# A change to a kernel

A Trainium2 kernel in raw Bass. Each change is traced through the code before it is run; then its result is given, and at the end why.

## The inputs

From the reference program:

~~~python
kernel_name = 'mk_adaln_d1_jaxref_r4_47b42b'
~~~

The reference program's inputs, by name, type and shape:

~~~text
L0_attn_input_: float32 [4, 512, 512]
L0_attn_in_proj_w: float32 [3136, 512]
L0_attn_conv1d_weight: float32 [2048, 1, 4]
L0_attn_conv1d_bias: float32 [2048]
L0_attn_z_bias: float32 [1024]
L0_attn_D: float32 [64]
L0_attn_out_proj_w: float32 [512, 1024]
L0_ffn_weight: float32 [512, 512]
L0_ffn_bias: float32 [512]
L0_c: float32 [4, 512]
L0_wmod: float32 [512, 3072]
~~~

## The kernel

This version passes the check below. Parts that the changes do not touch are left out, as marked.

~~~python
from contextlib import ExitStack
import concourse.bass as bass
from concourse import mybir
F32 = mybir.dt.float32
F32R = mybir.dt.float32r
ALU = mybir.AluOpType
ACT = mybir.ActivationFunctionType
P = 128
NB, L, D = 4, 512, 512
DI, NG, NS, NH = 1024, 8, 64, 64
HD = DI // NH
HG = NH // NG
KC = D // P
Q = 64
NC = L // Q
GP = NG // 2
U_TOK = 2 * Q
# ... lines 18 to 27 left out
R_NEG, R_POS, R_ALL = 64, 80, 84
# ... lines 29 to 45 left out
def overlaid(nc, ctx, name, shape):
    with nc.sbuf_tensor(name, shape, F32R) as early:
        pass
    late = ctx.enter_context(nc.sbuf_tensor(name + "_place", shape, F32))
    return early, late
def adaln_kernel(nc, x, w_in, conv_w, conv_b, z_bias, d_skip, w_out, w_ffn, b_ffn, cond, w_mod, out):
    with ExitStack() as ctx:
        s = Shared()
        def sb(name, shape, dt=F32):
            return ctx.enter_context(nc.sbuf_tensor(name, shape, dt))
        s.bank = [ctx.enter_context(nc.psum_tensor(f"bank{i}", [P, 512], F32)) for i in range(6)]
        s.pair = ctx.enter_context(nc.psum_tensor("pair", [P, 2, 512], F32))
        s.bank += [s.pair[:, 0, :], s.pair[:, 1, :]]
        s.A, s.DB, s.XT, s.GB = (s.bank[4], s.bank[5], s.bank[0]), s.bank[1], s.bank[2], s.bank[3]
        s.ident = sb("ident", [P, P])
        s.mod_t = sb("mod_t", [P, 4, KC, NB])
        s.h_hi = sb("h_hi", [P, NB, KC, L], F32R)
        s.h_lo, h_place = overlaid(nc, ctx, "h_lo", [P, NB, KC, L])
# ... lines 64 to 67 left out
        s.w_lo, s.w_place = overlaid(nc, ctx, "w_lo", [P, NT, KC, P])
# ... lines 69 to 71 left out
        s.ea_d = nc.dram_tensor("ea_scratch", (NB * NH, L), F32).ap()
        s.dd_d = nc.dram_tensor("dd_scratch", (NB * NH, L), F32).ap()
        s.a_d = nc.dram_tensor("a_scratch", (2, NB * NH, L), F32).ap()
        s.cd_d = nc.dram_tensor("cd_scratch", (2, NH, 2 * NC), F32).ap()
        s.g_d = nc.dram_tensor("gate_scratch", (2, NB, D), F32).ap()
        s.w_hi, late = overlaid(nc, ctx, "w_hi", [P, NT, KC, P])
        s.ga, s.bias, s.alpha = late[:, 0:4, :, :].rearrange("p b k n -> p b (k n)"), *(
            late[:, 4 + i, :, :].rearrange("p k n -> p (k n)") for i in range(2))
        with nc.sbuf_tensor("R", [R_ALL, 2, 2, HG * Q], F32R) as s.R:
            pass
        s.gb = sb("gb", [P, NB, D])
        s.Lm = sb("Lm", [R_ALL, 2, 2, U_TOK], F32R)
# ... lines 84 to 110 left out
def early_tail(nc, s, ctx):
    def sb(name, shape, dt=F32):
        return ctx.enter_context(nc.sbuf_tensor("t_" + name, shape, dt))
    def sem(name):
        return ctx.enter_context(nc.semaphore("t_" + name))
# ... lines 116 to 134 left out
def first_part(nc, s, outer, x, w_in, conv_w, conv_b, z_bias, d_skip, cond, w_mod):
    def sem(name):
        return outer.enter_context(nc.semaphore("p_" + name))
    def kept(name, shape):
        return outer.enter_context(nc.sbuf_tensor("p_" + name, shape, F32))
    chunk_on = kept("chunk_on", [P, L])
    scT, st, mv, rstd = kept("scT", [P, KC, 32]), kept("st", [P, 16, 6]), kept("mv", [P, 16, 2]), kept("rstd", [P, 16, 2])
    half, dcol, cde = kept("half", [P, 1]), kept("dcol", [P, 1]), kept("cde", [P, 2, NC])
    grow = kept("grow", [2 * NB * KC, P])
    gs, ga = kept("gs", [P, 2, NB, KC]), kept("ga", [P, 2, NB, KC])
    with ExitStack() as ctx:
        def sb(name, shape, dt=F32):
            return ctx.enter_context(nc.sbuf_tensor("p_" + name, shape, dt))
        c4, th4, row = sb("c4", [NB, D]), sb("th4", [NB, D]), sb("row", [P, 2, D])
        wa_raw, xn2, _ = sb("wa_raw", [NH, D]), sb("xn2", [P, 2, D]), sb("pad5", [P, 4, D])
        wraw, wst = sb("wraw", [P, 2, D]), sb("wst", [P, 2, 2 * P])
        stage, hf = sb("stage", [R_ALL, 2 * HG * Q]), sb("hf", [P, 2, L])
        wm = sb("wm", [P, KC, 2 * D])
        xt, xn = sb("xt", [P, 4, D]), sb("xn", [P, 2, D])
        lstage, _ = sb("lstage", [R_ALL, 2 * U_TOK]), sb("pad2", [P, P])
        wa_hi, wa_lo, _ = sb("wa_hi", [P, KC, 3 * NH], F32R), sb("wa_lo", [P, KC, 3 * NH], F32R), sb("pad3", [P, 2, P])
# ... lines 156 to 159 left out
    konst, kcopy, zeroed = sem("konst"), sem("kcopy"), sem("zeroed")
# ... lines 161 to 163 left out
    zero_sc = sem("zero_sc")
# ... lines 165 to 168 left out
    wa_pe, wa_act, wa_dve, gpc_half = sem("wa_pe"), sem("wa_act"), sem("wa_dve"), sem("gpc_half")
# ... lines 170 to 178 left out
    start.d_scr, start.d_dd, start.h_lo, start.w_pool, start.zeroed, start.kcopy, start.we_ev = (
        d_scr, d_dd, h_lo, w_pool, zeroed, kcopy, we_ev)
    start.w_act, start.h_act, start.wt_pe, start.sec_pe, start.a_pe, start.d_gate, start.gpc_half = w_act, h_act, wt_pe, sec_pe, a_pe, d_gate, gpc_half
# ... lines 182 to 185 left out
    MOD, DTB = s.bank[6], s.bank[7]
    def hb(n):
        return s.bank[(0, 1, 2, 3, 4, 5, 0, 1, 1, 2, 3, 6, 1, 2, 3, 6)[n]]
# ... lines 189 to 209 left out
    def late_columns(sec):
        return MOD.rearrange("p (k c r) -> p c k r", k=KC, c=4)[:, sec - GA, :, 0:NB]
    def gate_columns():
        return MOD.rearrange("p (k c r) -> p c r k", k=KC, c=4)[:, 0:4:3, 0:NB, :]
    def w_bank(n):
        return s.bank[W_BANK[n // 2]][:, n % 2 * 2 * P:(n % 2 + 1) * 2 * P]
    def sync(sp):
        wmv = w_mod.rearrange("(k p) n -> p k n", p=P)
        xv = x.rearrange("b (t p) d -> (b t) p d", p=P)
        def load_x(i):
            if i >= 8:
                sp.wait_ge(ln_n, i - 7)
            sp.dma_start(x_of(i), xv[i]).then_inc(x_ready(i), 16)
        def load_early_rows(i):
            sp.dma_start(wm[:, 2 * i:2 * i + 2, :], wmv[:, 2 * i:2 * i + 2, 0:2 * D]).then_inc(d_wm[i], 16)
        def load_late_rows(k):
            sp.wait_ge(sec_pe, max(k, 1))
            sp.dma_start(wm_late[:, k % 2, :], wmv[:, k, 2 * D:6 * D]).then_inc(d_wm[k % 2], 16)
        def load_weights(t):
            if t >= 2:
                sp.wait_ge(wt_pe, 2 * (t - 2) + 2)
            first = tile_rows(0, W_TILE[t])
            sp.dma_start(wraw[:, t % 2, :], w_in[first:first + P, :]).then_inc(d_w[t % 2], 16)
        def load_small():
            cwv = conv_w.rearrange("(g p) o k -> p g (o k)", p=P)
            cbv = conv_b.rearrange("(g p o) -> p g o", p=P, o=1)
            zbv = z_bias.rearrange("(g p o) -> p g o", p=P, o=1)
            dv = d_skip.rearrange("(h o) -> h o", o=1)
            with nc.allow_non_contiguous_dma(reason="small vectors laid out by partition"):
                for t in range(4):
                    n = slice(t, 8, 2) if t < 2 else slice(4 * t, 4 * t + 4)
                    o = t * (KS + 1)
                    sp.dma_start(s.gpc[:, :, o:o + KS], cwv[:, n, :]).then_inc(d_small, 16)
                    sp.dma_start(s.gpc[:, :, o + KS:o + KS + 1], cbv[:, n, :]).then_inc(d_small, 16)
                for t in range(2):
                    sp.dma_start(s.gpc[:, :, 20 + t:21 + t], zbv[:, t:8:2, :]).then_inc(d_small, 16)
                sp.dma_start(dcol[0:64, :], dv).then_inc(d_small, 16)
                sp.dma_start(dcol[64:128, :], dv).then_inc(d_small, 16)
        sp.dma_start(c4[:, :], cond).then_inc(d_c, 16)
        for i in range(4):
            load_x(i)
        load_early_rows(0)
        load_early_rows(1)
        sp.dma_start(wa_raw[:, :], w_in[2 * DI + 2 * NG * NS:, :]).then_inc(d_wa, 16)
        for i in range(4, 8):
            load_x(i)
        load_weights(0)
        load_weights(1)
        load_small()
        for i in range(8, 14):
            load_x(i)
        load_weights(2)
        load_x(14)
        load_x(15)
        load_weights(3)
        load_late_rows(0)
        load_late_rows(1)
        load_weights(4)
        load_weights(5)
        load_late_rows(2)
        load_late_rows(3)
    def store_decays(sp, pb):
        rows2 = slice(pb * P, pb * P + P)
        hi, sums, ea = (s.chain[:, pb, i, :] for i in (2, 3, 4))
        sp.wait_ge(a_act[pb], B_HI)
        sp.dma_start(s.a_d[0, rows2, :], hi).then_inc(d_scr[pb], 16)
        sp.wait_ge(a_v[pb], A_LO)
        sp.dma_start(s.a_d[1, rows2, :], sums).then_inc(d_scr[pb], 16)
        sp.wait_ge(a_act[pb], B_CD)
        sp.dma_start(s.ea_d[rows2, :], ea).then_inc(d_scr[pb], 16)
        for q in range(2):
            with nc.allow_non_contiguous_dma(reason="a few decays per head"):
                sp.dma_start(s.cd_d[pb, :, q * NC:(q + 1) * NC], cde[64 * q:64 * q + 64, pb, :]).then_inc(d_scr[pb], 16)
        sp.wait_ge(d_scr[pb], 5 * 16)
    def store_skips(sp, pb):
        sp.wait_ge(a_skip, 2 * pb + 2)
        sp.dma_start(s.dd_d[pb * P:pb * P + P, :], s.chain[:, pb, 0, :]).then_inc(d_dd[pb], 16)
        sp.wait_ge(d_dd[pb], 16)
    def store_gates(sp):
        sp.wait_ge(gate_ready, 1)
        sp.dma_start(s.g_d.rearrange("g b (k p) -> (g b k) p", p=P), grow[:, :]).then_inc(d_gate, 16)
    def gpsimd(pool):
        pool.memset(half[:, :], -0.5).then_inc(konst, 1)
        pool.wait_ge(konst, 1)
        pool.memset(s.ident[:, :], 0.0).then_inc(konst, 1)
        pool.wait_ge(konst, 2)
# ... lines 296 to 301 stand in the diff
            pool.wait_ge(konst, 3)
            pool.affine_select(out=mrow, in_=mrow, compare_op=ALU.is_ge, fill=-BIG,
                               base=0, pattern=[[0, 2 * HG], [1, Q]], channel_multiplier=-1).then_inc(konst, 1)
            lrow = lstage[0:64, :].rearrange("p (r z) -> p r z", z=Q)
            pool.wait_ge(konst, 4)
            pool.affine_select(out=lrow, in_=lrow, compare_op=ALU.not_equal, fill=1.0,
                               base=0, pattern=[[0, 4], [-1, Q]], channel_multiplier=1).then_inc(konst, 1)
            drow = stage[64:80, :].rearrange("p (q h s) -> p q h s", q=2, h=HG)
            pool.wait_ge(konst, 5)
            pool.affine_select(out=drow, in_=drow, compare_op=ALU.not_equal, fill=-1.0,
                               base=0, pattern=[[0, 2], [-1, HG], [0, Q]], channel_multiplier=1).then_inc(konst, 1)
            pool.wait_ge(konst, 6)
            pool.affine_select(out=drow, in_=drow, compare_op=ALU.not_equal, fill=-1.0,
                               base=-HG, pattern=[[0, 2], [-1, HG], [0, Q]], channel_multiplier=1).then_inc(konst, 1)
            ones = lstage[64:R_ALL, :].rearrange("p (q c z) -> p q c z", q=2, c=2)
            even, odd = ones[:, :, 0, :], ones[:, :, 1, :]
            pool.wait_ge(konst, 7)
            pool.affine_select(out=even, in_=even, compare_op=ALU.is_ge, fill=0.0,
                               base=17, pattern=[[0, 2], [0, Q]], channel_multiplier=-1).then_inc(konst, 1)
            pool.wait_ge(konst, 8)
            pool.affine_select(out=odd, in_=odd, compare_op=ALU.is_ge, fill=0.0,
                               base=-18, pattern=[[0, 2], [0, Q]], channel_multiplier=1).then_inc(konst, 1)
        def chunk_starts():
            cmv = chunk_on[:, :].rearrange("p (c q) -> p c q", q=Q)
            pool.wait_ge(konst, 9)
            pool.affine_select(out=cmv, in_=cmv, compare_op=ALU.not_equal, fill=0.0,
                               base=0, pattern=[[0, NC], [1, Q]], channel_multiplier=0).then_inc(konst, 1)
        def low_part(n):
            b, k = n // KC, n % KC
            pool.wait_ge(h_act, n + 1)
            pool.tensor_tensor(s.h_lo[:, b, k, :], hf_of(n), s.h_hi[:, b, k, :].bitcast(F32),
                               ALU.subtract).then_inc(h_lo[0], 1)
        def roots(n):
            a, b = ROOTS[n]
            pool.wait_ge(ln_st, b)
            pool.tensor_scalar(rstd[:, a:b, 0:1], mv[:, a:b, 1:2], EPS, None, ALU.add).then_inc(ln_eps, 1)
            pool.wait_ge(ln_eps, n + 1)
            pool.tensor_tensor(rstd[:, a:b, 1:2], rstd[:, a:b, 0:1], half[:, :].unsqueeze(1).broadcast_to([P, b - a, 1]),
                               ALU.pow).then_inc(ln_rs, 1)
        def weights(n):
            t, w = W_TILE[n // 2], slice(2 * (n % 2), 2 * (n % 2) + 2)
# ... lines 343 to 351 stand in the diff
        for n in range(4):
            low_part(n)
        weights(0)
        weights(1)
        roots(3)
        low_part(4)
        low_part(6)
        for n in range(2, 8):
            weights(n)
        roots(4)
        for n in range(8, 12):
            weights(n)
        pool.wait_ge(a_v[0], A_DT)
        for n in range(8, 16):
            low_part(n)
        pool.wait_ge(t_pe, 16)
        pool.memset(s.Xp[:, :, :, :], 0.0).then_inc(zeroed, 1)
    def statistics(dve, i):
        dve.wait_ge(x_ready(i), 16 * (i // 8 + 1))
        dve.bn_stats(st[:, i, :], x_of(i)).then_inc(ln_bn, 1)
# ... lines 372 to 388 stand in the diff
        def modulation(n):
            dve.wait_ge(mod_pe, 1)
            dve.tensor_scalar(s.mod_t[:, n, :, :].rearrange("p (j i) b -> p j i b", j=2), early_columns((CA, SA)[n]),
                              1.0 - n % 2, None, ALU.add).then_inc(mod_ready, 1)
        def normalize(i):
            dve.wait_ge(ln_rs, rooted(i))
            if i >= 4:
                dve.wait_ge(t_pe, i - 3)
            dve.tensor_scalar(xn_of(i), x_of(i), mv[:, i, 0:1], rstd[:, i, 1:2],
                              ALU.subtract, ALU.mult).then_inc(ln_n, 1)
        def low_part(n):
            b, k = n // KC, n % KC
# ... lines 401 to 418 stand in the diff
        normalize(6)
        normalize(7)
        for i in range(8, 12):
            statistics(dve, i)
        normalize(8)
        low_part(5)
        low_part(7)
        normalize(9)
        normalize(10)
        normalize(11)
        statistics(dve, 12)
        statistics(dve, 13)
        dve.wait_ge(d_small, 16 * N_SMALL)
        dve.tensor_scalar(s.gpc[:, :, :], s.gpc[:, :, :], 0.5, None, ALU.mult).then_inc(gpc_half, 1)
        statistics(dve, 14)
        statistics(dve, 15)
        softplus(dve, 0)
        finish_times(dve, 0)
        sums(dve, 0)
        normalize(12)
        low_sums(dve, 0)
        for i in range(13, 16):
            normalize(i)
        convolve(0)
        convolve(1)
        silu(0)
        convolve(2)
        silu(1)
        convolve(3)
        silu(2)
        silu(3)
    def mlp_columns(dve):
        for n in (2, 3):
            dve.wait_ge(mod_pe, 2)
            dve.tensor_scalar(s.mod_t[:, n, :, :], late_columns((CB, SB)[n - 2]),
                              1.0 - n % 2, None, ALU.add).then_inc(mod_ready, 1)
    def gate_values(dve):
        dve.wait_ge(gate_abs, 1)
        dve.tensor_scalar(gs[:, :, :, :], gate_columns(), 0.0, 2.0, ALU.is_ge, ALU.mult).then_inc(gate_v, 1)
        dve.tensor_scalar(ga[:, :, :, :], ga[:, :, :, :], 0.25, None, ALU.max).then_inc(gate_v, 1)
        dve.wait_ge(gate_v, 2)
        dve.scalar_tensor_tensor(out=ga[:, :, :, :], in0=gs[:, :, :, :], scalar=-1.0, in1=ga[:, :, :, :],
                         op0=ALU.add, op1=ALU.mult).then_inc(gate_v, 1)
    def chained(dve, pb, count):
        dve.wait_ge(a_v[pb], count)
    def softplus(dve, pb):
        e, pl = s.chain[:, pb, 1, :], s.chain[:, pb, 3, :]
        dve.wait_ge(a_exp[pb], 3)
        dve.tensor_scalar(pl, e, LOG1P[-1], None, ALU.mult).then_inc(a_v[pb], 1)
        for i, c in enumerate(LOG1P[-2:4:-1]):
            chained(dve, pb, 1 + i)
            dve.scalar_tensor_tensor(out=pl, in0=pl, scalar=c, in1=e, op0=ALU.add, op1=ALU.mult).then_inc(a_v[pb], 1)
    def finish_times(dve, pb):
        dt, e, pl = (s.chain[:, pb, i, :] for i in (0, 1, 3))
        for i, c in enumerate(LOG1P[4::-1]):
            chained(dve, pb, 6 + i)
            dve.scalar_tensor_tensor(out=pl, in0=pl, scalar=c, in1=e, op0=ALU.add, op1=ALU.mult).then_inc(a_v[pb], 1)
        chained(dve, pb, 11)
        dve.tensor_tensor(dt, pl, dt, ALU.add).then_inc(a_v[pb], 1)
        chained(dve, pb, 12)
        dve.tensor_scalar(e, dt, DT_MAX, -1.0, ALU.min, ALU.mult).then_inc(a_v[pb], 1)
    def sums(dve, pb):
        end, pl = s.chain[:, pb, 1, :], s.chain[:, pb, 3, :]
        plv = pl.rearrange("p (c q) -> p c q", q=Q)
        dve.wait_ge(konst, 10)
        chained(dve, pb, A_DT)
        dve.tensor_tensor_scan(out=pl, data0=chunk_on[:, :], data1=end, initial=0.0,
                               op0=ALU.mult, op1=ALU.add).then_inc(a_v[pb], 1)
        chained(dve, pb, A_SUM)
        dve.tensor_tensor(end.rearrange("p (c q) -> p c q", q=Q), plv[:, :, Q - 1:Q].broadcast_to([P, NC, Q]), plv,
                          ALU.subtract).then_inc(a_v[pb], 1)
    def low_sums(dve, pb):
        hi, pl = s.chain[:, pb, 2, :], s.chain[:, pb, 3, :]
        dve.wait_ge(a_act[pb], B_CD)
        dve.tensor_tensor(pl, pl, hi, ALU.subtract).then_inc(a_v[pb], 1)
    def skips(dve, pb):
        dt = s.chain[:, pb, 0, :]
        dve.reciprocal(dt, dt).then_inc(a_skip, 1)
        dve.wait_ge(a_skip, 2 * pb + 1)
        dve.tensor_scalar(dt, dt, dcol[:, 0:1], None, ALU.mult).then_inc(a_skip, 1)
    def decays(act, pb):
        end, hi, pl, ea = (s.chain[:, pb, i, :] for i in (1, 2, 3, 4))
        act.wait_ge(a_v[pb], A_END)
        act.activation(hi.bitcast(F32R), pl, ACT.Copy).then_inc(a_act[pb], 1)
        act.activation(ea, pl, ACT.Exp).then_inc(a_act[pb], 1)
        act.activation(cde[:, pb, :], pl.rearrange("p (c q) -> p c q", q=Q)[:, :, Q - 1], ACT.Exp).then_inc(a_act[pb], 1)
        act.activation(end, end, ACT.Exp).then_inc(a_act[pb], 1)
    def end_copy(act, pb):
        act.wait_ge(we_pe, pb + 1)
        for i in range(UPS):
            act.activation(s.wend[:, :, 2 * pb:2 * pb + 2, i, :],
                           s.XT[:, i * P:(i + 1) * P].rearrange("p (q g h) -> p g q h", q=2, g=GP),
                           ACT.Copy).then_inc(we_ev, 1)
    def softplus_inputs(act, pb):
        act.wait_ge(a_pe, pb + 1)
        act.activation(s.chain[:, pb, 0, :], DTB[:, :], ACT.Relu).then_inc(a_exp[pb], 1)
        act.activation(s.chain[:, pb, 1, :], DTB[:, :], ACT.Abs).then_inc(a_exp[pb], 1)
        act.wait_ge(a_exp[pb], 2)
        act.activation(s.chain[:, pb, 1, :], s.chain[:, pb, 1, :], ACT.Exp, scale=-1.0).then_inc(a_exp[pb], 1)
    def scalar(act, linear, tanh):
        act.wait_ge(d_c, 16)
        act.activation(th4[:, :], c4[:, :], ACT.Tanh, scale=0.5).then_inc(cond_step, 1)
        def make_h(n):
            b, k = n // KC, n % KC
            act.wait_ge(mod_ready, 2)
            act.wait_ge(t_pe, 4 * b + 4)
            scale, bias = s.mod_t[:, 0, k, b:b + 1], s.mod_t[:, 1, k, b:b + 1]
            act.activation(s.h_hi[:, b, k, :], hb(n)[:, :], ACT.Identity, scale=scale, bias=bias)
            if n >= 4:
                wait_low(act, n - 4)
            act.activation(hf_of(n), hb(n)[:, :], ACT.Identity, scale=scale, bias=bias).then_inc(h_act, 1)
        def weights(n):
            t, hh = W_TILE[n // 2], n % 2
            act.wait_ge(wt_pe, n // 2 * 2 + 2)
            act.activation(s.w_hi[:, t, 2 * hh:2 * hh + 2, :],
                           w_bank(n).rearrange("p (k r) -> p k r", k=2), ACT.Copy)
            if n >= 2:
                act.wait_ge(w_pool, n - 1)
            act.activation(wst[:, hh, :], w_bank(n), ACT.Copy).then_inc(w_act, 1)
        def copy_rows(late):
# ... lines 539 to 551 stand in the diff
        weights(1)
        for n in range(4, 8):
            make_h(n)
        for n in range(2, 8):
            weights(n)
        softplus_inputs(act, 0)
        weights(8)
        weights(9)
        act.wait_ge(gpc_half, 2)
        linear(0)
        weights(10)
        weights(11)
        make_h(8)
        make_h(9)
        make_h(10)
# ... lines 567 to 572 stand in the diff
        make_h(13)
        tanh(0)
        make_h(14)
        make_h(15)
        tanh(1)
        linear(3)
        tanh(2)
        end_copy(act, 0)
        tanh(3)
    def gate_sizes(act):
        act.wait_ge(mod_ready, 4)
        act.activation(ga[:, :, :, :], gate_columns(), ACT.Abs).then_inc(gate_abs, 1)
    def gate_rows(act):
        softplus_inputs(act, 1)
        act.wait_ge(gate_pe, 1)
        act.activation(grow[:, :], MOD[0:2 * NB * KC, 0:P], ACT.Copy).then_inc(gate_ready, 1)
    def end_turn(pe, pb):
        pe.wait_ge(a_act[pb], B_WE)
        for i in range(UPS):
            ins = pe.transpose(s.XT[:, i * P:(i + 1) * P], s.chain[:, pb, 1, i * P:(i + 1) * P], s.ident[:, :])
        ins.then_inc(we_pe, 1)
    def turn_rows(pe, late):
        pe.wait_ge(sec_cp, 1 + late)
        dst = MOD if late else MODA
        for k in range(KC if late else 2):
            ins = pe.transpose(dst[:, k * P:(k + 1) * P], row[:, late, k * P:(k + 1) * P], s.ident[:, :])
        ins.then_inc(mod_pe, 1)
    def dt_inputs(pe, pb, q):
        wait_low(pe, 4 * (2 * pb + q) + 3)
        if (pb, q) == (1, 0):
            pe.wait_ge(sec_cp, 2)
        first = 64 - 64 * q
        for k in range(KC):
            for n, (wt, h) in enumerate(((wa_hi, s.h_hi), (wa_hi, s.h_lo), (wa_lo, s.h_hi))):
                ins = pe.matmul(DTB[:, :], wt[:, k, first:first + P], h[:, 2 * pb + q, k, :],
                                start=(q == 0 and k == 0 and n == 0), stop=(q == 1 and k == KC - 1 and n == 2))
        if q == 1:
            ins.then_inc(a_pe, 1)
    def turn_sections(pe):
        pe.wait_ge(h_act, 16)
        turn_rows(pe, 1)
    def gate_turn(pe):
        pe.wait_ge(gate_v, 3)
        pe.transpose(MOD[0:2 * NB * KC, 0:P], ga[:, :, :, :].rearrange("p g b k -> p (g b k)"), s.ident[:, :]).then_inc(gate_pe, 1)
        pe.wait_ge(gate_ready, 1)
        pe.wait_ge(a_exp[1], 2)
    def tensor(pe, project):
        pe.wait_ge(cond_step, 2)
        pe.wait_ge(konst, 3)
        for k in range(KC):
            ins = pe.transpose(MOD[:, k * NB:(k + 1) * NB], c4[:, k * P:(k + 1) * P], s.ident[0:NB, 0:NB])
        ins.then_inc(cond_step, 1)
        def early_sections():
            for k in range(KC):
                if k % 2 == 0:
                    pe.wait_ge(d_wm[k // 2], 16)
                for j in range(4):
                    ins = pe.matmul(DTB[32 * j:32 * j + 32, 0:2 * P], scT[:, k, :], wm[:, k, j * 2 * P:(j + 1) * 2 * P],
                                    start=(k == 0), stop=(k == KC - 1))
            ins.then_inc(sec_pe, 1)
        def late_sections(k):
            pe.wait_ge(d_wm[k % 2], 16 * (k // 2 + 2))
            if k == 0:
                pe.wait_ge(w_act, 10)
            for j in range(4):
                ins = pe.matmul(DTB[32 * j:32 * j + 32, :], scT[:, k, :], wm_late[:, k % 2, j * D:(j + 1) * D],
                                start=(k == 0), stop=(k == KC - 1))
            ins.then_inc(sec_pe, 1)
        def turn(i):
            b = i // 4
            pe.wait_ge(ln_n, i + 1)
            if i == 4:
                pe.wait_ge(wa_dve, 1)
            if i == 8:
                pe.wait_ge(h_act, 8)
                pe.wait_ge(w_act, 4)
            if i == 12:
                pe.wait_ge(h_act, 12)
            for k in range(KC):
                n = 4 * b + k
                if i == 4 and k >= 2:
                    pe.wait_ge(h_act, n - 5)
                ins = pe.transpose(hb(n)[:, (i % 4) * P:(i % 4 + 1) * P], xn_of(i)[:, k * P:(k + 1) * P], s.ident[:, :])
            ins.then_inc(t_pe, 1)
        def weights(n):
            t, hh = n // 2, n % 2
            pe.wait_ge(d_w[t % 2], 16 * (t // 2 + 1))
            if n == 0:
                pe.wait_ge(mod_ready, 2)
            if n == 2:
                pe.wait_ge(h_act, 3)
            if n == 4:
                pe.wait_ge(h_act, 7)
            if n == 6:
                pe.wait_ge(h_act, 6)
            if n == 8:
                pe.wait_ge(a_exp[0], 2)
            if n == 10:
                pe.wait_ge(w_act, 6)
            for k in range(2):
                ins = pe.transpose(w_bank(n)[:, k * P:(k + 1) * P],
# ... lines 674 to 688 stand in the diff
        turn(4)
        turn(5)
        weights(2)
        weights(3)
        turn(6)
        turn(7)
        dt_inputs(pe, 0, 0)
        weights(4)
        weights(5)
        weights(6)
        weights(7)
        dt_inputs(pe, 0, 1)
        project(0, 0)
        project(0, 1)
        weights(8)
        weights(9)
        weights(10)
        weights(11)
        for i in range(8, 12):
            turn(i)
        late_sections(0)
        project(1, 0)
        project(1, 1)
        late_sections(1)
        project(2, 0)
        project(2, 1)
        late_sections(2)
        late_sections(3)
        for i in range(12, 16):
            turn(i)
        dt_inputs(pe, 1, 0)
        project(3, 0)
        project(3, 1)
        pe.wait_ge(h_act, 14)
        end_turn(pe, 0)
    start.sync, start.tensor, start.scalar, start.vector, start.gpsimd = sync, tensor, scalar, vector, gpsimd
    start.store_decays, start.store_skips, start.store_gates = store_decays, store_skips, store_gates
    start.softplus, start.finish_times, start.sums, start.low_sums, start.skips = softplus, finish_times, sums, low_sums, skips
    start.decays, start.end_copy, start.end_turn = decays, end_copy, end_turn
    start.gate_turn, start.gate_rows, start.gate_values, start.wait_low = gate_turn, gate_rows, gate_values, wait_low
    start.turn_sections, start.dt_inputs, start.gate_sizes, start.mlp_columns = turn_sections, dt_inputs, gate_sizes, mlp_columns
    start.weights_ready = lambda t: 2 * W_TILE.index(t) + 2
    return start
def tile_order():
    pre = [(0, 0), (0, 1), (0, 2), (0, 3)]
    places = [(1, 0), (1, 1), (1, 2)]
    for n in range(STEPS - 1):
        places += [(n + 1, 3), (n, 5), (n + 2, 0), (n, 4), (n + 2, 1), (n + 2, 2)]
    places += [(STEPS - 1, 5), (STEPS - 1, 4)]
    order, at, end = list(pre), {}, {}
    for p, (n, t) in enumerate(places):
        if n >= STEPS:
            continue
        for part in range(2):
            half = 2 * p + part
            slot = 4 * (half // 3) + 1 + half % 3
            at[slot] = (len(order), part)
        end[len(order)] = slot
        order.append((n, t))
    return order, at, end
TILES, PART_AT, TILE_END = tile_order()
TILE_NO = {nt: k for k, nt in enumerate(TILES)}
CONVS = [sum(t < 4 for _, t in TILES[:k]) for k in range(len(TILES) + 1)]
CONV_LAG = {0: 1, 1: 2, 2: 1, 3: 2}
TANH_LAG = {0: 3, 1: 4, 2: 3, 3: 4, 4: 2, 5: 2}
SILU_LAG = {0: 4, 1: 4, 2: 4, 3: 5, 4: 2, 5: 3}
def due(slot, lag):
    return [k for k, end in TILE_END.items() if TILES[k][1] in lag and end + lag[TILES[k][1]] == slot + 8]
W_ORDER = [0, 1, 2, 3, 5, 4]
W_AT = {16 + 15: 0, 32: 1, 35: 2, 36: 3, 39: 4, 40: 5, 43: 6, 44: 7, 59: 8, 60: 9, 63: 10, 64: 11}
NWP, NWO, NWF = 12 * (GP - 1), 16, 8
OUT_UNIT = 50
def piece_at(slot):
    gp, r = slot // 64, slot % 64
    if r == 0 and gp > 0:
        return (gp - 1) * 12 + 11
    if r in W_AT and gp < GP - 1:
        return gp * 12 + W_AT[r]
    j = (slot - 4 * OUT_UNIT - 3) // 4 * 2 + (slot % 4 == 0)
    if slot >= 4 * OUT_UNIT + 3 and slot % 4 in (3, 0) and j < NWO + NWF:
# ... lines 769 to 773 left out
def main_part(nc, s, outer, start, x, w_in, w_out, w_ffn, b_ffn):
    with ExitStack() as ctx:
        def sb(name, shape, dt=F32):
            return ctx.enter_context(nc.sbuf_tensor("m_" + name, shape, dt))
        def sem(name):
            return outer.enter_context(nc.semaphore("m_" + name))
# ... lines 780 to 836 left out
        def sync(sp, tail):
# ... lines 838 to 846 left out
            def load_decays(u):
                gp, b = u // (NB * UPS), u // UPS % NB
                for c in range(2):
                    first = R_POS + 2 * c
                    sp.dma_start(s.R[first:first + 2, u % 2, :, :].bitcast(F32).rearrange("r q (h s) -> r (q h) s", s=Q),
                                 a_v[:, b, gp, :, chunk(u, c)]).then_inc(rl_ready[u % 2], 16)
                for r in range(2):
                    first = R_NEG + HG * r
                    sp.dma_start(s.Lm[first:first + HG, u % 2, :, :].bitcast(F32),
# ... lines 856 to 891 left out
            sp.wait_ge(start.kcopy, 4)
# ... lines 893 to 951 left out
        def tensor(pe, tail):
# ... lines 953 to 969 left out
            def decay(u, q):
# ... lines 971 to 973 left out
                pe.matmul(DB[:, :], s.Lm[:, u % 2, q, :], s.R[:, u % 2, q, :], start=True, stop=True).then_inc(d_done, 1)
# ... lines 975 to 1095 left out
        def scalar(act, tail):
# ... lines 1097 to 1113 left out
            def spread(u):
# ... lines 1115 to 1118 left out
                act.activation(out, XT[:, 0:2 * P].rearrange("p (j e d) -> p j e d", e=2, d=HD), ACT.Copy).then_inc(xp_done, 1)
            def copy_b(u):
                act.wait_ge(bt_done, u + 1)
                wait(act, st_done, u)
                act.activation(BTs[:, :], GB[:, 0:P], ACT.Copy).then_inc(bt_read, 1)
            def weights(i):
# ... lines 1125 to 1127 left out
                if i >= NWP + NWO:
                    act.wait_ge(in_done, TILE_NO[LAST - 1, 4] + 1)
                    act.activation(s.sign[:, 2 * half:2 * half + 2, rows_of(i)], turned, ACT.Copy, scale=2.0, bias=-1.0).then_inc(w_copied, 1)
# ... lines 1131 to 1134 left out
                act.activation(high_of(i), turned, ACT.Copy)
                act.activation(wst[:, half, :], XT[:, 0:256], ACT.Copy).then_inc(w_copied, 1)
# ... lines 1137 to 1172 left out
            act.activation(s.alpha, XT[:, :], ACT.Copy).then_inc(s.al_done, 1)
# ... lines 1174 to 1285 left out
        def gpsimd(pool, tail):
            def weigh(u):
# ... lines 1288 to 1290 left out
                if u == 0:
                    pool.wait_ge(start.kcopy, 4)
# ... lines 1293 to 1323 left out
            def split(i):
# ... lines 1325 to 1327 left out
                pool.tensor_tensor(low_of(i), wst[:, i % 2, :].rearrange("p (k r) -> p k r", k=2),
                                   high_of(i).bitcast(F32), ALU.subtract).then_inc(w_lo_done, 1)
# ... lines 1330 to 1369 left out
def tail_part(nc, s, ctx, main, x, out):
    def sb(name, shape, dt=F32):
        return ctx.enter_context(nc.sbuf_tensor("t_" + name, shape, dt))
    def sem(name):
        return ctx.enter_context(nc.semaphore("t_" + name))
    KI, TT = DI // P, L // P
    hf, h_hi = sb("hf", [P, 2, KC, P]), sb("h_hi", [P, 2, KC, P], F32R)
    h_lo = sb("h_lo", [P, 2, KC, P], F32R)
# ... lines 1378 to 1386 left out
    konst, gb_read, scaled = sem("konst"), sem("gb_read"), sem("scaled")
# ... lines 1388 to 1431 left out
    def high_y(act, st):
        act.wait_ge(s.d_y[st.b], st.gp * 16 + 16)
        wait(act, op_done, st.n(1, -1))
        act.activation(y_hi[:, st.b % 2, :, :], yt_v(st.b), ACT.Copy).then_inc(yhi_done, 1)
    def scalar(act):
        def normalize(st):
# ... lines 1438 to 1441 left out
            act.activation(rstd[:, st.b % 2, 2:3], down[:, st.b % 2:st.b % 2 + 1], ACT.Copy,
# ... lines 1443 to 1449 left out
        def step(st):
# ... lines 1451 to 1460 left out
            if is_last(st):
                for k in range(KC):
# ... lines 1463 to 1465 left out
            for k in range(KC):
                ins = modulated(st, k, h_hi)
            ins.then_inc(hhi_done, 1)
            for k in range(KC):
# ... lines 1470 to 1477 left out
    def low_y(pool, st):
        pool.wait_ge(yhi_done, st.n(1, 1))
        pool.tensor_tensor(y_lo[:, st.b % 2, :, :], yt_v(st.b), y_hi[:, st.b % 2, :, :].bitcast(F32),
                           ALU.subtract).then_inc(ylo_done, 1)
    def gpsimd(pool):
# ... lines 1483 to 1504 left out
        pool.memset(half[:, :], -0.5).then_inc(konst, 1)
        pool.wait_ge(konst, 1)
# ... lines 1507 to 1531 left out
    def vector(dve):
# ... lines 1533 to 1536 left out
        def split(st):
# ... lines 1538 to 1542 left out
            dve.tensor_tensor(h_lo[:, st.b % 2, :, :], hf[:, st.b % 2, :, :], h_hi[:, st.b % 2, :, :].bitcast(F32),
                              ALU.subtract).then_inc(hlo_done, 1)
# ... lines 1545 to 1557 left out
        def split_last(st):
            wait(dve, ffn_done, st.n(1, -1))
            for k in range(KC):
                dve.wait_ge(hhi_done, st.n(1, 1) + k)
                dve.wait_ge(hf_done, st.n(1, 1) + k)
                dve.tensor_tensor(h_lo[:, st.b % 2, k, :], hf[:, st.b % 2, k, :], h_hi[:, st.b % 2, k, :].bitcast(F32),
                                  ALU.subtract).then_inc(hlo_done, 1)
# ... lines 1565 to 1600 left out
    def tensor(pe):
        def turn(st):
            i = st.b % 2
            pe.wait_ge(xn_done, st.n(1, 1))
            wait(pe, hf_done, st.n(1, -1))
            if st.n(1, 0) == 0:
                pe.wait_ge(main.silu_done, len(TILES))
            if st.n(1, 0) == 1:
                pe.wait_ge(main.exp_done, 2 * NU)
            for k in range(KC):
                ins = pe.transpose(TB[i][:, k * P:(k + 1) * P], xn[:, i, k * P:(k + 1) * P], s.ident[:, :])
            ins.then_inc(tr_done, 1)
        def linear(st):
# ... lines 1614 to 1621 left out
            for k in range(KC):
                if is_last(st):
                    pe.wait_ge(hlo_done, st.n(1, 1) + k)
                for n, h in enumerate((h_hi, h_lo)):
                    ins = pe.matmul(FB[i][:, :], h[:, i, k, :], s.sign[:, k, :], start=(k == 0 and n == 0),
                                    stop=(k == KC - 1 and n == 1))
            ins.then_inc(ffn_done, 1)
        def step(st):
# ... lines 1630 to 1632 left out
            turn(st)
# ... lines 1634 to 1663 left out
~~~

## The check

Each version is built for the chip and then run in the instruction-level simulator with its race detector on. The run must end, and the outputs must be finite and agree with the reference within bounds. A version can fail by a data race, a semaphore race, a deadlock, NaN or inf, wrong values, a read of memory that it has not written, or a refusal by the build. The simulator fills memory that was never written with NaN and refuses most reads of bytes that still belong to an earlier tile. The race detector takes semaphore waits and drains, with what follows from them, as order. Queue order serves between TensorE's matmuls and transposes, except in the row-tile case below; on another engine it does not order a compute instruction's write after an earlier compute instruction's read, whatever the distance. It also counts as data races, when nothing orders them, two engines on one PSUM bank and 32-partition quadrant, reads included; two matmuls from different row tiles of one tiling mode into one bank and quadrant; and two Pool instructions in which different Q7 cores both read or both write the same 16 partitions, the cores being counted from each operand's start partition. A wait on an engine's compute instruction covers its earlier compute instructions. Most reads of SBUF or PSUM bytes last written under another tensor's name are refused, padding included.

## Change 1, to the kernel above

~~~diff
--- before.py
+++ after.py
@@ -296,6 +296,8 @@
         pool.affine_select(out=s.ident[:, :], in_=s.ident[:, :], compare_op=ALU.not_equal, fill=1.0,
                            base=0, pattern=[[-1, P]], channel_multiplier=1).then_inc(konst, 1)
         pool.memset(scT[:, :, :], 0.0).then_inc(zero_sc, 1)
+        pool.memset(wa_hi[:, :, :].bitcast(F32), 0.0).then_inc(zero_sc, 1)
+        pool.memset(wa_lo[:, :, :].bitcast(F32), 0.0).then_inc(zero_sc, 1)
         def constant_shapes():
             mrow = stage[0:64, :].rearrange("p (h s) -> p h s", s=Q)
             pool.wait_ge(gpc_half, 1)
@@ -343,9 +345,8 @@
             pool.wait_ge(w_act, n + 1)
             pool.tensor_tensor(s.w_lo[:, t, w, :], wst[:, n % 2, :].rearrange("p (k r) -> p k r", k=2),
                                s.w_hi[:, t, w, :].bitcast(F32), ALU.subtract).then_inc(w_pool, 1)
+        roots(0)
         constant_shapes()
-        pool.wait_ge(konst, 9)
-        roots(0)
         chunk_starts()
         roots(1)
         roots(2)
@@ -372,17 +373,13 @@
         dve.wait_ge(ln_bn, i + 1)
         dve.bn_aggr(mv[:, i, :], st[:, i, :]).then_inc(ln_st, 1)
     def vector(dve, convolve, silu):
-        dve.memset(wa_hi[:, :, :].bitcast(F32), 0.0)
-        dve.memset(wa_lo[:, :, :].bitcast(F32), 0.0)
-        dve.memset(stage[:, :], 0.0)
-        dve.memset(lstage[0:64, :], 0.0)
-        dve.memset(lstage[64:R_ALL, :], 1.0)
-        dve.memset(chunk_on[:, :], 1.0).then_inc(gpc_half, 1)
         dve.wait_ge(d_c, 16)
         dve.wait_ge(cond_step, 1)
         dve.scalar_tensor_tensor(out=c4[:, :], in0=th4[:, :], scalar=1.0, in1=c4[:, :],
                                  op0=ALU.add, op1=ALU.mult).then_inc(cond_step, 1)
         dve.wait_ge(cond_step, 3)
+        for i in range(2):
+            statistics(dve, i)
         dve.wait_ge(zero_sc, 1)
         dve.tensor_scalar(scT[:, :, 0:NB], MOD[:, 0:KC * NB].rearrange("p (k b) -> p k b", k=KC),
                           0.5, None, ALU.mult).then_inc(cond_step, 1)
@@ -401,18 +398,22 @@
             dve.wait_ge(h_act, n + 1)
             dve.tensor_tensor(s.h_lo[:, b, k, :], hf_of(n), s.h_hi[:, b, k, :].bitcast(F32),
                               ALU.subtract).then_inc(h_lo[1], 1)
-        for i in range(4):
+        for i in range(2, 4):
             statistics(dve, i)
+        dve.memset(stage[:, :], 0.0)
+        dve.memset(lstage[0:64, :], 0.0)
+        dve.memset(lstage[64:R_ALL, :], 1.0)
+        dve.memset(chunk_on[:, :], 1.0).then_inc(gpc_half, 1)
         for i in range(4):
             normalize(i)
-        dve.wait_ge(gpc_half, 1)
-        dve.wait_ge(wa_act, 1)
-        dve.tensor_tensor(wa_lo[:, :, 64:128], s.bank[5][:, 0:KC * NH].rearrange("p (k h) -> p k h", k=KC),
-                          wa_hi[:, :, 64:128].bitcast(F32), ALU.subtract).then_inc(wa_dve, 1)
         for i in range(4, 7):
             statistics(dve, i)
         modulation(0)
         modulation(1)
+        dve.wait_ge(zero_sc, 3)
+        dve.wait_ge(wa_act, 1)
+        dve.tensor_tensor(wa_lo[:, :, 64:128], s.bank[5][:, 0:KC * NH].rearrange("p (k h) -> p k h", k=KC),
+                          wa_hi[:, :, 64:128].bitcast(F32), ALU.subtract).then_inc(wa_dve, 1)
         normalize(4)
         normalize(5)
         statistics(dve, 7)
@@ -539,13 +540,10 @@
             act.wait_ge(sec_pe, 5 if late else 1)
             cols = slice(0, D if late else 2 * P)
             act.activation(row[:, late, cols], DTB[:, cols], ACT.Copy).then_inc(sec_cp, 1)
-        act.wait_ge(konst, 9)
-        for i in range(2):
-            act.activation(s.R[:, i, :, :].rearrange("p q n -> p (q n)"), stage[:, :], ACT.Copy).then_inc(kcopy, 1)
-            act.activation(s.Lm[:, i, :, :].rearrange("p q n -> p (q n)"), lstage[:, :], ACT.Copy).then_inc(kcopy, 1)
+        copy_rows(0)
         act.wait_ge(wa_pe, 1)
+        act.wait_ge(zero_sc, 3)
         act.activation(wa_hi[:, :, 64:128], s.bank[5][:, 0:KC * NH].rearrange("p (k h) -> p k h", k=KC), ACT.Copy).then_inc(wa_act, 1)
-        copy_rows(0)
         for n in range(4):
             make_h(n)
         weights(0)
@@ -567,6 +565,10 @@
         make_h(11)
         linear(1)
         linear(2)
+        act.wait_ge(konst, 9)
+        for i in range(2):
+            act.activation(s.R[:, i, :, :].rearrange("p q n -> p (q n)"), stage[:, :], ACT.Copy).then_inc(kcopy, 1)
+            act.activation(s.Lm[:, i, :, :].rearrange("p q n -> p (q n)"), lstage[:, :], ACT.Copy).then_inc(kcopy, 1)
         decays(act, 0)
         copy_rows(1)
         make_h(12)
@@ -674,15 +676,13 @@
                                    wraw[:, t % 2, (2 * hh + k) * P:(2 * hh + k + 1) * P], s.ident[:, :])
             ins.then_inc(wt_pe, 1)
         pe.wait_ge(cond_step, 4)
-        turn(0)
-        turn(1)
+        for i in range(4):
+            turn(i)
+        early_sections()
         pe.wait_ge(d_wa, 16)
         for k in range(KC):
             ins = pe.transpose(s.bank[5][:, k * NH:(k + 1) * NH], wa_raw[:, k * P:(k + 1) * P], s.ident[0:NH, 0:NH])
         ins.then_inc(wa_pe, 1)
-        early_sections()
-        turn(2)
-        turn(3)
         turn_rows(pe, 0)
         weights(0)
         weights(1)
~~~

### Trace

1. Diff in order.
 - Pool: two new memsets of `wa_hi` and `wa_lo`, so `zero_sc` now reaches 3.
 - Pool: `roots(0)` moves ahead of `constant_shapes()`, and the `konst` 9 wait goes.
 - DVE: six leading memsets go. Those of `stage`, `lstage` and `chunk_on` (with `gpc_half`) come back after `statistics` 3. `statistics` 0 and 1 move before the scT write.
 - DVE: the `wa_lo` subtraction (bank 5) moves after `modulation(1)`, now behind `zero_sc` 3.
 - ACT: the R/Lm copies (`kcopy` 1..4) move from the start to after `linear(2)`. `copy_rows(0)` moves ahead of the `wa_hi` copy, which gains `zero_sc` 3.
 - PE: `turn(0..3)`, then `early_sections`, then the wa transposes into bank 5, then `turn_rows(pe, 0)`.

2. New Pool memsets. Both operands are SBUF at partition 0, in the float32 view that DVE used, so they are legal on Pool. `zero_sc` goes 1, 2, 3 from one engine. Can another increment meet `dve.wait_ge(zero_sc, 1)`? Each Q7 core takes its instructions first in, first out, and an instruction completes when all eight are done, so the first increment belongs to scT. That closes it.

3. Who touches wa_hi and wa_lo next? ACT writes `wa_hi[:, :, 64:128]` after `act.wait_ge(zero_sc, 3)`. DVE writes the middle of wa_lo after `dve.wait_ge(zero_sc, 3)` and `wa_act` 1. PE reads both in `dt_inputs`, after `turn(4)` waited `wa_dve` 1. That increment follows both waits, so the memsets, the ACT copy and the DVE result are all covered. The removed DVE wait on `gpc_half` 1 covered the old DVE memset, which no longer exists.

4. Pool cores. The Trainium skill's GPSIMD page says consecutive Pool instructions are no barrier between cores. The check counts cores from the operand's start partition, so `drow` at partitions 64:80 is served by core 0, while a full-height op serves them with core 4. Does removing `pool.wait_ge(konst, 9)` expose this?
 - `roots(0)` now precedes. It is followed by mrow (konst 4) and lrow (konst 5), both at partition 0. drow waits `konst` 5, which covers lrow and everything before it, `roots(0)` included.
 - Next waits: 6, then even at 7, odd at 8. Odd raises konst to 9.
 - The next full-height op is `chunk_starts`, behind its own `pool.wait_ge(konst, 9)`. `roots(1)` comes later still.
 So the deleted wait is replaced by one inside `chunk_starts`.

5. `roots(0)` reads `half`: `pool.wait_ge(konst, 1)` stands earlier. It reads mv after `ln_st`. If its upper bound is 2 or 4 (ROOTS is not printed), DVE supplies those counts before any normalize. The scT write between them waits `zero_sc` 1, given before `roots(0)`, and `cond_step` 3, which needs PE, `konst` 3 and ACT's tanh. No cycle.

6. stage, lstage and chunk_on. The last DVE memset increments `gpc_half` to 1. `constant_shapes` waits for 1, and the earlier DVE memsets are covered. The second increment is the later scaling of `s.gpc` on the same engine, so waits at 1 and 2 keep their meaning. The scan of chunk_on waits `konst` 10, reached by chunk_starts: 3 plus mrow, lrow, drow twice, even, odd, chunk = 10.

7. Startup progress. DVE: statistics 0 to 3, memsets, then normalize 0 to 3. Pool finishes constants after `gpc_half` 1 and serves later roots. PE: turns 0 to 3 with `ln_n` 1 to 4, then early sections raise `sec_pe` to 1. ACT: `copy_rows(0)` gives `sec_cp` 1. PE: wa transposes give `wa_pe` 1, then `turn_rows` gives `mod_pe` 1. ACT: the wa copy gives `wa_act` 1. DVE: modulation gives `mod_ready` 2, then `wa_lo` gives `wa_dve` 1. PE `weights(0)` needs `mod_ready` 2 and `turn(4)` needs `wa_dve` 1. Every wait points at something already reachable. Sync issues both early row loads and wa_raw before its first dependence on `ln_n` (`load_x(8)`).

8. PSUM. Turns 0 to 3 write banks 0 to 3 (hb), early sections bank 7, wa bank 5. ACT reads bank 5 after `wa_pe`, and DVE reads it after `wa_act`, so the two readers are ordered. Could `turn_rows` hit bank 5 through MODA, whose bank is not printed? In the passing order PE's `turn_rows` had no order against DVE's bank 5 read, which the check would have rejected, so MODA is elsewhere. `turn(4)`'s write to hb(5), bank 5, follows `wa_dve`. `modulation` reads MODA; PE goes on only after `mod_ready` 2.

9. Late R/Lm copies. ACT waits `konst` 9, so the sources are complete. Readers: `decay` in the main part reads Lm and R. Main's sync waits `start.kcopy` 4, and so does Pool in `weigh(0)`. Does `kcopy` at its new place form a cycle? `linear(2)` needs project(2, ·), which follows `late_sections(0)` and `(1)`; their rows come from `load_late_rows(0)` and `(1)`, issued in first_part's sync behind `sec_pe` 1. Those do not need `kcopy`. `decays(act, 0)` follows the copies, so a sync queue blocked on `kcopy` is released.

10. R shares its bytes with gb. gb takes gate values, and the printed gate store waits `gate_ready`, raised in `gate_rows`, after this ACT stream. That precedes no late copy.

11. Lifetime of stage and lstage. They now live until after `linear(2)`, while `linear(0)` and `linear(1)` run earlier. The `with ExitStack()` region of first_part is reused by main's tensors. Could a linear or convolution output, or extra hf slots (`hf_of` is not printed, and `wait_low(act, n - 4)` hints at four slots), lie on stage? The allocations in the left-out lines decide this. The printed lines show guards on `kcopy` exactly for Pool's `weigh(0)` and main's sync, and no printed tensor overlaps stage before that. The point stays a residual risk without a shown fault.

12. Weighing. No unordered access, cycle or unwritten read follows from the printed lines. The riskiest new access is ACT's late read of stage and lstage; its sources are closed by `act.wait_ge(konst, 9)`, and later use is gated by `wait_ge(start.kcopy, 4)`. Reuse of stage's bytes before that is the only likely way to fail. The forecast is that the version should pass.

Verdict before the run: it passes the check (chance of passing: 70 in 100).

### Result

The version passed the check. It also gave the right result on a Trainium2 chip.

## Why change 1 passed

A near version failed with a data race:

~~~text
RaceCondition: Serialization hazard (Pool instruction with Q7 core 4 writing SBUF partitions 64-79 then Pool instruction with Q7 core 0 writing SBUF partitions 64-79): the earlier instruction is Pool instruction #13 and engine Pool is only synchronized with Pool instructions through #7 when the current instruction issues; two Q7 cores both reading, or both writing, the same 16 SBUF partitions at the same time can corrupt data and hang the Pool engine (seen on trn2 hardware). Make the Pool engine wait for the earlier instruction's completion before it issues the current one.
Earlier instruction:
[cut]
~~~

From that version to this one:

~~~diff
--- before.py
+++ after.py
@@ -297,10 +297,6 @@
                            base=0, pattern=[[-1, P]], channel_multiplier=1).then_inc(konst, 1)
         pool.memset(scT[:, :, :], 0.0).then_inc(zero_sc, 1)
-        pool.memset(wa_hi[:, :, :].bitcast(F32), 0.0)
-        pool.memset(wa_lo[:, :, :].bitcast(F32), 0.0)
-        pool.memset(chunk_on[:, :], 1.0)
-        pool.memset(lstage[0:64, :], 0.0)
-        pool.memset(lstage[64:R_ALL, :], 1.0)
-        pool.memset(stage[:, :], 0.0).then_inc(gpc_half, 1)
+        pool.memset(wa_hi[:, :, :].bitcast(F32), 0.0).then_inc(zero_sc, 1)
+        pool.memset(wa_lo[:, :, :].bitcast(F32), 0.0).then_inc(zero_sc, 1)
         def constant_shapes():
             mrow = stage[0:64, :].rearrange("p (h s) -> p h s", s=Q)
@@ -405,4 +401,8 @@
         for i in range(2, 4):
             statistics(dve, i)
+        dve.memset(stage[:, :], 0.0)
+        dve.memset(lstage[0:64, :], 0.0)
+        dve.memset(lstage[64:R_ALL, :], 1.0)
+        dve.memset(chunk_on[:, :], 1.0).then_inc(gpc_half, 1)
         for i in range(4):
             normalize(i)
@@ -411,4 +411,5 @@
         modulation(0)
         modulation(1)
+        dve.wait_ge(zero_sc, 3)
         dve.wait_ge(wa_act, 1)
         dve.tensor_tensor(wa_lo[:, :, 64:128], s.bank[5][:, 0:KC * NH].rearrange("p (k h) -> p k h", k=KC),
@@ -542,5 +543,5 @@
         copy_rows(0)
         act.wait_ge(wa_pe, 1)
-        act.wait_ge(gpc_half, 1)
+        act.wait_ge(zero_sc, 3)
         act.activation(wa_hi[:, :, 64:128], s.bank[5][:, 0:KC * NH].rearrange("p (k h) -> p k h", k=KC), ACT.Copy).then_inc(wa_act, 1)
         for n in range(4):
~~~

The easiest break is on Pool. Cores are counted from the operand's start partition, so a full-height instruction serves partitions 64-79 with core 4, and one starting at 64 serves them with core 0. The check states this rule, the message reports those two cores on those partitions, and the Trainium skill's GPSIMD reference adds that consecutive Pool instructions are no barrier.

Here Pool's full-height writes before `drow` are `s.ones`, `half`, the ident ops, `scT`, `wa_hi`, `wa_lo` and `rstd` in `roots(0)`. Its first write starting at 64 is `drow`, behind `pool.wait_ge(konst, 5)`. The fifth increment is on `lrow`, so that wait covers every earlier Pool instruction. `pool.wait_ge(ln_eps, n + 1)` in `roots(0)` had already covered the two wa memsets. The return to full height, `chunk_starts`, waits `konst` 9, set by `odd`, the last op starting at 64.

The near version had Pool memset `chunk_on`, then `lstage[0:64, :]`, then `lstage[64:R_ALL, :]` with no wait. Its last wait was `konst` 2, covering the ident memset. That memset is likely #7, and #13 is likely `chunk_on`. The current instruction is likely `lstage[64:R_ALL, :]`; the message cut does not name it. This version puts those memsets on DVE, whose `gpc_half` increment gates `constant_shapes`, while consumers of the wa memsets wait for `zero_sc` 3.

The trace in hindsight. The forecast was right. Step 4 decided it: it named the core 0 against core 4 danger at partitions 64:80 and closed it with `konst` 5 on the way in and 9 on the way out. The recount agrees: ident 3, mrow 4, lrow 5, drow 6 and 7, even 8, odd 9, chunk 10. It did not mention the `ln_eps` wait, which covers the wa memsets earlier. Step 5 rested on the unprinted `ROOTS`, step 8 inferred where `MODA` lies, step 10 relied on call order left out, and steps 9 and 11 on left-out readers and placements. The pass settles the doubts of steps 8 and 11 for the checker; the chip run gave the right result as well.

To carry over. When fills move onto Pool, list its neighbouring writes by start partition, and look for a Pool wait on the earlier one's completion between a full-height operand and one starting at partition 64.
